# A change to a kernel

A Trainium2 kernel in raw Bass. Each change is traced through the code before it is run; then its result is given, and at the end why.

## The inputs

From the reference program:

~~~python
kernel_name = 'mk_prb_d1_jaxref_r8_6c5516'
~~~

The reference program's inputs, by name, type and shape:

~~~text
L0_attn_hidden_states: float32 [4, 1024, 128]
L0_attn_Wq: float32 [128, 128]
L0_attn_bq: float32 [128]
L0_attn_Wk: float32 [32, 128]
L0_attn_bk: float32 [32]
L0_attn_Wv: float32 [32, 128]
L0_attn_bv: float32 [32]
L0_attn_Wo: float32 [128, 128]
L0_attn_bo: float32 [128]
L0_ffn_w_gate: int32 [384, 128]
L0_ffn_w_up: int32 [384, 128]
L0_ffn_w_down: int32 [128, 384]
~~~

## The kernel

This version passes the check below. Parts that the changes do not touch are left out, as marked.

~~~python
from contextlib import ExitStack
import concourse.bass as bass
from concourse import mybir
F32 = mybir.dt.float32
BF16 = mybir.dt.bfloat16
I32 = mybir.dt.int32
ALU = mybir.AluOpType
ACT = mybir.ActivationFunctionType
AX = mybir.AxisListType
B, T, D = 4, 1024, 128
H, G = 16, 4
HD = D // H
KV = H // G
HID = 384
P = 128
W = 512
NT = T // P
NTT = B * NT
NG = B * KV
PARTS = 3
BLOCKS = ((0, 1), (0, 0), (0, 2), (1, 0), (1, 1), (2, 0))
MAX_ROW = len(BLOCKS) * HD
SCORE_ROW = MAX_ROW + PARTS
E_ROWS = 64
PAIRS = G // 2
NH = T // W
HT = NT // NH
STEPS = NH * NT
HW = W // 2
SLOTS = 2
HU = G * HT * 2
AU = NH * HU
PER = AU // STEPS
LEAD = 48
S_BANKS = 3
RING = 4
FIRST_RING = 3
SG = G * STEPS
CH = T * B // NG
CT = CH // P
FC = HID // P
VC = 32
SCALE = HD ** -0.5
DEQUANT = 1.0 / 127.0
EPS = 1e-5
C_S0, C_Q, C_K = 0, 2 * D, 4 * D
C_V = C_K + 2 * 32
C_O = C_V + 32
C_ALL = C_O + D
B_S0, B_S1, B_Q, B_V = 0, 2, 4, 6
Q_ROWS = P - HD * KV
PROJECTED = (1, 0, 2, 3)
assert len(PROJECTED) == B
PE_XN, PE_S1, PE_V, PE_VT, PE_Q = (3, 5, 7, 9), (11, 13, 15, 17), (19, 21), (23, 24), tuple(range(26, 42, 2))
NEG_BEHIND = HU + 1
MAX, GATE, UP, DOWN, NEG_T, CTX, STAGE, PROJ = "max", "gate", "up", "down", "neg_T", "ctx", "stage", "proj"
JOB_AT = {1: (GATE, 0), 2: (UP, 0), 3: (GATE, 1), 4: (UP, 1), 5: (NEG_T, 1), 6: (GATE, 2), 7: (UP, 2), 8: (CTX, 0),
          10: (DOWN, 0), 11: (DOWN, 1), 13: (NEG_T, 0), 16: (CTX, 1)}
MIDDLE = (GATE, UP, DOWN, PROJ)
OUTS = 2 * B
def output_steps(u):
    return {9: (STAGE, u), 12: (PROJ, 2 * u), 14: (PROJ, 2 * u + 1)}
OUT_AT = {KV * (b + 1) + 1 + h: output_steps(2 * b + h) for b in range(B - 1) for h in range(2)}
OUT_AT[NG - 1] = output_steps(OUTS - 2)
def ahead(jobs):
    return 2 if jobs and jobs[0][0] in MIDDLE else 3
def step_order(g, s):
    units = [(MAX, n) for n in range(PER * s + LEAD, PER * (s + 1) + LEAD) if g < NG - 1 or n < AU]
    jobs = [JOB_AT[s]] if s in JOB_AT and (g < NG - 1 or JOB_AT[s] != (NEG_T, 0)) else []
    jobs += [OUT_AT[g][s]] if g in OUT_AT and s in OUT_AT[g] else []
    n = ahead(jobs)
    return units[:n] + jobs + units[n:]
def group_order(g):
    if g < 0:
        return [(MAX, AU + LEAD + i) for i in range(PER)]
    order = [o for s in range(1, STEPS + (g < NG - 1)) for o in step_order(g, s)]
    if g == NG - 1:
        order += [JOB_AT[STEPS], (STAGE, OUTS - 1), (PROJ, 2 * OUTS - 2), (PROJ, 2 * OUTS - 1)]
    return order
def ring_slots(g):
    return sum(len(group_order(k)) for k in range(g))
def unit(a):
    h, r = divmod(a, AU // NH)
    return h, (1, 0, 3, 2)[r % G], r // (2 * G), r // G % 2
def score_bank(u):
    return u % S_BANKS if u < SG - 1 else 1
def score_before(u):
    return max(v for v in range(-SG, u) if score_bank(v % SG) == score_bank(u))
def attention_swiglu(nc, x, wf, wi, biases, bo, tables, identity, out):
    q_rows = nc.dram_tensor("q_rows", (NG, G, len(BLOCKS), HD, T), BF16, kind="Internal").ap()
    k_rows = nc.dram_tensor("k_rows", (NG, len(BLOCKS), HD, T), BF16, kind="Internal").ap()
    with ExitStack() as ctx:
        def sb(name, shape, dt=F32):
            return ctx.enter_context(nc.sbuf_tensor(name, shape, dt))
        def sem(name):
            return ctx.enter_context(nc.semaphore(name))
        def sems(name, n=2):
            return [sem(f"{name}{i}") for i in range(n)]
        ident = sb("ident", [P, P])
        ident16 = sb("ident16", [P, P], BF16)
# ... lines 101 to 108 left out
        ctx_all = sb("ctx_all", [P, NT, NG, G * HD])
# ... lines 110 to 114 left out
        kc = [sb(f"kc{i}", [P, T], BF16) for i in range(2)]
        probs = sb("probs", [P, SLOTS, G, W])
        acc_sb = sb("acc_sb", [P, NH, W])
# ... lines 118 to 127 left out
        rec = sb("rec", [P, NH, HT, G])
# ... lines 129 to 139 left out
                    for i in range(2))
        part = sb("part", [P, 2, PARTS, T], BF16)
        v_T = sb("v_T", [P, T])
        raw = [sb("raw0", [P, 2, T])[:, :, :],
               xn[:, 0:2, :, :].rearrange("p n t d -> p n (t d)"),
               xn[:, 2:4, :, :].rearrange("p n t d -> p n (t d)"), sb("raw", [P, 2, T])[:, :, :]]
        ctx_T = v_T
        acc_ps = ctx.enter_context(nc.psum_tensor("acc_ps", [P, W], F32))
        banks = ctx.enter_context(nc.psum_tensor("banks", [P, S_BANKS + RING, W], F32))
        s_ps = banks[:, 0:4, :].rearrange("p (n h) w -> p n h w", n=2)
        xnt_banks = (banks[:, 0, :], acc_ps[:, :])
        def bank(slot):
            return banks[:, S_BANKS + (slot + PER) % RING, :]
        def first_bank(slot):
            return banks[:, 4 + (slot - LEAD - 1) % FIRST_RING, :]
        def first_slot(a):
            return a + (a > NEG_BEHIND)
        x_in = sems("x_in", B)
        w_in = sem("w_in")
        const_in = sem("const_in")
        ffn_in = sem("ffn_in")
        ones_set = sem("ones_set")
        ones_done = sem("ones_done")
        stat = sem("stat")
        sd_done = sem("sd_done")
# ... lines 165 to 197 left out
        max_done = sem("max_done")
# ... lines 199 to 204 left out
        exp_done = sem("exp_done")
        pv_done = sem("pv_done")
        acc_copied = sem("acc_copied")
        ffn_up = sem("ffn_up")
        gu_done = sem("gu_done")
        gated_done = sem("gated_done")
        hid_done = sem("hid_done")
        ffn_down = sem("ffn_down")
        y_done = sem("y_done")
        ctx_ps = sem("ctx_ps")
        rec_done = sem("rec_done")
        normed = sem("normed")
        ctx_T_ps = sem("ctx_T_ps")
        ctx_T_done = sem("ctx_T_done")
        o_ps = sem("o_ps")
        o_done = sem("o_done")
        out_stored = sem("out_stored")
        NEG = 4
        NEG_ROWS = PARTS * PAIRS * HT
        Q_STEPS = 7
        DMAS = 16 * 2 * 2
        DMAS_C = 16 * 2 * (NH + 1)
        BLOCK_DMAS = 16 * len(BLOCKS)
        block = ctx.enter_context(nc.Block())
        def context_half(g, h):
            return ctx_all[:, h * HT:(h + 1) * HT, g, :].rearrange("p t (j d) -> p t j d", j=G)
        def normalise(eng, ops, b, done, halves=1):
            for t in range(NT):
                n = b * NT + t
                last = ops.tensor_scalar(xn[:, b, t, :], y_all[:, n, :], rstd[:, n:n + 1], shift[:, n:n + 1],
                                         ALU.mult, ALU.add)
                if (t + 1) % (NT // halves) == 0:
                    last.then_inc(done, 1)
        HALF = [slice(h * W, (h + 1) * W) for h in range(2)]
        @block.sync
        def _(sp):
            for b in range(B):
                sp.dma_start(y_all[:, b * NT:(b + 1) * NT, :],
                             x[b].rearrange("(t p) d -> p t d", p=P)).then_inc(x_in[b], 16)
            def load_k(g, k_buf, loaded):
                for e in range(2):
                    sp.dma_start(k_buf[e * E_ROWS:e * E_ROWS + MAX_ROW, :],
                                 k_rows[g].rearrange("b d t -> (b d) t")).then_inc(loaded, 16)
            def load_q(g, q_buf, loaded):
                for e in range(2):
                    heads = q_rows[g].rearrange("(a e) b d t -> e (b d) a t", e=2)[e]
                    rows = slice(e * E_ROWS, e * E_ROWS + MAX_ROW)
                    if q_buf in qa:
                        sp.dma_start(q_buf[rows, :, :], heads).then_inc(loaded, 16)
                    else:
                        for h in range(NH):
                            sp.dma_start(q_buf[rows, h, :, :], heads[:, :, h * W:(h + 1) * W]).then_inc(loaded, 16)
            def load_parts(g, q_buf, k_buf, loaded):
                load_k(g, k_buf, loaded)
                load_q(g, q_buf, loaded)
            def load_neg(g, h, par):
                sp.wait_ge(neg_T_done, NH * g + h + 1)
                for e in range(2):
                    rows = qc[par][e * E_ROWS + MAX_ROW:e * E_ROWS + SCORE_ROW, h, :, :]
                    sp.dma_start(rows.rearrange("n a c -> n (a c)"),
                                 neg_max_T[e * NEG_ROWS:(e + 1) * NEG_ROWS, :]).then_inc(neg_loaded, 16)
            def store_k(g, rows, slot, n, stored):
                for i, (c, _) in enumerate(BLOCKS):
                    if c == n:
                        sp.dma_start(k_rows[g, i, :, :], part[rows, slot, n, :]).then_inc(stored, 16)
            def store_q(g, rows, slot, n, stored):
                for i, (_, c) in enumerate(BLOCKS):
                    if c == n:
                        sp.dma_start(q_rows[g, :, i, :, :].rearrange("g j d t -> (g j) d t"),
                                     part[rows, slot, n, :]).then_inc(stored, 16)
            ready = (part_hi, part_mid, part_lo)
            for n in range(PARTS):
# ... lines 277 to 289 left out
            def group(g, par, left):
                if left > 1:
                    sp.wait_ge(pv_done, STEPS * g + SLOTS)
                    load_parts(g + 1, qc[1 - par], kc[1 - par], qc_loaded[1 - par])
                load_neg(g, 1, par)
                if g == 0:
                    sp.wait_ge(q_step, Q_STEPS)
                    for n in range(PARTS):
                        store_k(slice(KV, NG), slice(P - Q_ROWS, P), 1, n, k_stored[1])
                        store_q(slice(KV - 1, KV), slice(0, P - Q_ROWS), 1, n, q_stored_too[1])
                if g == 1:
                    sp.wait_ge(k_stored[1], BLOCK_DMAS)
                    sp.wait_ge(q_stored_too[1], BLOCK_DMAS)
                if left > 2:
                    sp.wait_ge(a_ready, AU * (g + 1))
                    load_parts(g + 2, qa[par], ka[par], qa_loaded[par])
                if left > 1:
                    load_neg(g + 1, 0, 1 - par)
            for g in range(NG):
                group(g, g % 2, min(3, NG - g))
            for u in range(2 * OUTS):
                sp.wait_ge(o_done, u + 1)
                sp.dma_start(out[u // 4, (u % 4) * HW:(u % 4 + 1) * HW, :].rearrange("(t p) d -> p t d", p=P),
                             y_all[:, u * HT // 2:(u + 1) * HT // 2, :]).then_inc(out_stored, 16)
            sp.wait_ge(out_stored, 16 * 2 * OUTS)
        @block.gpsimd
        def _(pool):
            for i in range(2):
                for e in range(2):
                    nc.gpsimd.memset(kc[i][e * E_ROWS + 32:(e + 1) * E_ROWS, :], 1.0).then_inc(ones_set, 1)
            pool.wait_ge(ones_set, 4)
            pool.sem_inc(q_stored, 1)
# ... lines 322 to 354 left out
            def by_e(tile):
                return tile.rearrange("p (e c) -> p e c", e=2)
# ... lines 357 to 373 left out
            def copy_v(g, par):
                nc.gpsimd.tensor_copy(v_grp[par][:, :, 0:HD], v_all[:, :, g, :]).then_inc(v_grp_done, 1)
# ... lines 376 to 387 left out
            def later(b):
                split_later(b)
                for i, (_, n) in enumerate(BLOCKS):
                    pool.dma_start(q_rows[b * KV:(b + 1) * KV, :, i, :, :].rearrange("g j d t -> (g j) d t"),
                                   part[:, (b + 1) % 2, n, :]).then_inc(q_dma, 16)
                pool.wait_ge(q_dma, BLOCK_DMAS * b)
                pool.sem_inc(q_stored, 2)
            def hidden(g, c):
                n = FC * g + c
                if c == 0:
                    pool.wait_ge(ffn_down, CT * (g + 1))
                pool.wait_ge(gu_done, 3 * (n + 1))
                nc.gpsimd.tensor_tensor(gated[:, c, :], gu[:, c, 0:CH], gu[:, c, CH:2 * CH],
                                        ALU.mult).then_inc(gated_done, 1)
                pool.wait_ge(gated_done, 2 * n + 1)
                nc.gpsimd.tensor_tensor(th[:, c, :], th[:, c, :], gated[:, c, :], ALU.mult).then_inc(gated_done, 1)
                pool.wait_ge(gated_done, 2 * n + 2)
                nc.gpsimd.tensor_tensor(hid[:, c, :], th[:, c, :], gated[:, c, :], ALU.add).then_inc(hid_done, 1)
            def group(g, par):
                split_max(g, 1)
                for c in range(FC):
                    hidden(g, c)
                if g + 1 < NG:
                    split_max(g + 1, 0)
                if g + 1 < B:
                    later(g + 1)
                if g + 2 < NG:
                    pool.wait_ge(pv_done, STEPS * (g + 1) + SLOTS)
                    copy_v(g + 2, par)
            for g in range(NG):
                group(g, g % 2)
        @block.scalar
        def _(act):
            act.dma_start(ident[:, :], identity).then_inc(w_in, 16)
            act.dma_start(wf_sb[:, :], wf).then_inc(w_in, 16)
            act.dma_start(bias_sb[:, :], biases).then_inc(const_in, 16)
            act.dma_start(rope[:, :, :], tables).then_inc(const_in, 16)
            act.dma_start(bo_sb[:, :], bo.partition_broadcast(P)).then_inc(const_in, 16)
            act.dma_start(wi_sb[:, :], wi).then_inc(ffn_in, 16)
            act.sem_inc(exp_done, G)
            def root(tiles, n):
                act.wait_ge(stat, n)
                nc.scalar.activation(sd[:, tiles], ve[:, tiles], ACT.Sqrt).then_inc(sd_done, 1)
            def copy_xn_T(b):
                for h in range(2):
                    act.wait_ge(xnt_ps, 2 * b + h + 1)
                    nc.scalar.activation(xn_T[:, b * T + h * W:b * T + (h + 1) * W], xnt_banks[h],
                                         ACT.Copy).then_inc(xnt_done, 1)
            def split_high(h):
                act.wait_ge(rope_sum, h + 1)
                nc.scalar.activation(part[:, 0, 0, HALF[h]], rot[:, HALF[h]], ACT.Copy).then_inc(part_hi, 1)
            def split_mid(h):
                act.wait_ge(part_res, h + 1)
                nc.scalar.activation(part[:, 0, 1, HALF[h]], res[:, HALF[h]], ACT.Copy).then_inc(part_mid, 1)
            def copy_later(i, n):
                col = (B_Q if i else B_S1) + n
                act.wait_ge(q_ps, 2 * PROJECTED.index(i) + n + 1)
                nc.scalar.activation(raw[i][:, n, :], s_ps[:, n, :, :].rearrange("p a c -> p (a c)"), ACT.Identity,
                                     bias=bias_sb[:, col:col + 1]).then_inc(raw_done, 1)
            def copy_neg(g, h, ps):
                act.wait_ge(neg_T_ps, NH * g + h + 1)
                nc.scalar.activation(neg_max_T[:, :], ps.bitcast(BF16)[0:PARTS * G * HT, 0:P],
                                     ACT.Copy, scale=-1.0).then_inc(neg_T_done, 1)
            def copy_ctx_T(u, ps):
                if u > 1:
                    act.wait_ge(o_ps, 2 * (u - 1))
                act.wait_ge(ctx_T_ps, u + 1)
                nc.scalar.activation(ctx_T[:, (u % 2) * W:(u % 2 + 1) * W], ps, ACT.Copy).then_inc(ctx_T_done, 1)
            def exps(g, s, heads):
                for j in heads:
                    if j == 0:
                        act.wait_ge(pv_done, STEPS * g + s + 1)
                    act.wait_ge(scores_ready, SG * g + G * s + j + 1)
                    nc.scalar.activation(probs[:, s % SLOTS, j, :], banks[:, score_bank(G * s + j), :], ACT.Exp,
                                         scale=SCALE).then_inc(exp_done, 1)
            root(slice(0, NT), 2 * NT + 1)
            copy_xn_T(0)
            root(slice(NT, 2 * NT), 4 * NT + 2)
            split_high(0)
            split_high(1)
            split_mid(0)
            split_mid(1)
            copy_xn_T(1)
            act.wait_ge(const_in, 48)
            copy_later(1, 0)
            root(slice(2 * NT, NTT), 2 * NTT + 3)
            nc.scalar.preload_act_table(ACT.Exp)
            copy_later(1, 1)
            act.wait_ge(rstd_done, 3)
            for t in range(NT):
                n = (B - 1) * NT + t
                last = nc.scalar.activation(xn[:, B - 1, t, :], y_all[:, n, :], ACT.Identity,
                                            bias=shift[:, n:n + 1], scale=rstd[:, n:n + 1])
            last.then_inc(xn_done_act, 1)
            for b in range(2, B):
                copy_xn_T(b)
            for n in range(2):
                copy_later(0, n)
            act.wait_ge(vt_ps, 1)
            nc.scalar.activation(v_T[:, :], s_ps[:, 0, :, :], ACT.Identity,
                                 bias=bias_sb[:, B_V:B_V + 1]).then_inc(vt_done, 1)
            act.wait_ge(v_ps, 1)
            nc.scalar.activation(v_all[:, :, :, :], s_ps[:, 1, :, :], ACT.Copy).then_inc(v_done, 1)
            for i in PROJECTED[2:]:
                for n in range(2):
                    if (i, n) == (PROJECTED[-1], 0):
                        copy_neg(0, 0, first_bank(NEG_BEHIND + 1))
                    copy_later(i, n)
            act.wait_ge(rope_sum, 2)
            exps(0, 0, range(G))
            def group(g, left):
                slot = ring_slots(g)
                for s in range(1, STEPS + (left > 1)):
                    after = (g + (s + 1) // STEPS, (s + 1) % STEPS)
                    more = s + 1 < STEPS or left > 1
                    todo = step_order(g, s)
                    n_ahead = ahead([o for o in todo if o[0] != MAX])
                    if more:
                        exps(*after, range(n_ahead))
                    for kind, n in todo:
                        if kind == GATE:
                            act.wait_ge(hid_done, FC * g + n + 1)
                            act.wait_ge(ffn_up, 2 * (FC * g + n) + 1)
                            nc.scalar.activation(th[:, n, :], bank(slot)[:, 0:CH], ACT.Tanh,
                                                 scale=0.5).then_inc(gu_done, 1)
                            nc.scalar.activation(gu[:, n, 0:CH], bank(slot)[:, 0:CH], ACT.Copy).then_inc(gu_done, 1)
                        if kind == UP:
                            act.wait_ge(ffn_up, 2 * (FC * g + n) + 2)
                            nc.scalar.activation(gu[:, n, CH:2 * CH], bank(slot)[:, 0:CH],
                                                 ACT.Copy).then_inc(gu_done, 1)
                        if kind == NEG_T:
                            copy_neg(g + 1 - n, n, bank(slot))
                        if kind == STAGE:
                            copy_ctx_T(n, bank(slot))
                        slot += 1
                    if more:
                        exps(*after, range(n_ahead, G))
                    if s % NT == NT - 1:
                        act.wait_ge(pv_done, STEPS * g + s + 1 + SLOTS)
                        nc.scalar.activation(acc_sb[:, s // NT, :], acc_ps[:, :], ACT.Copy).then_inc(acc_copied, 1)
                if left == 1:
                    copy_ctx_T(OUTS - 1, bank(slot + 1))
            exps(0, 1, range(G))
            for g in range(NG):
                group(g, min(3, NG - g))
        @block.vector
        def _(dve):
            dve.sem_inc(normed, 1)
            dve.sem_inc(acc_copied, 1)
            for i in range(2):
                nc.vector.memset(v_grp[i][:, :, :], 0.0)
            nc.vector.memset(neg_max[:, :, :, :], 0.0)
            nc.vector.memset(nought[:, :], 0.0)
            dve.drain()
            for i in range(2):
                nc.vector.memset(v_grp[i][:, :, HD:HD + 1], 1.0).then_inc(ones_done, 1)
            def moments(b, before):
                dve.wait_ge(x_in[b], 16)
                for n in range(b * NT, (b + 1) * NT):
                    nc.vector.bn_stats(stats[:, n, :], y_all[:, n, :]).then_inc(stat, 1)
                dve.wait_ge(stat, before + NT)
                for n in range(b * NT, (b + 1) * NT):
                    nc.vector.bn_aggr(mv[:, n, :], stats[:, n, :]).then_inc(stat, 1)
            def add_eps(tiles, before):
                dve.wait_ge(stat, before)
                nc.vector.tensor_scalar(ve[:, tiles], mv[:, tiles, 1], EPS, None, ALU.add).then_inc(stat, 1)
            def root(tiles, i):
                n = 5 * i
                dve.wait_ge(sd_done, i + 1)
                nc.vector.reciprocal(rc[:, tiles], sd[:, tiles]).then_inc(newton, 1)
                dve.wait_ge(newton, n + 1)
                nc.vector.tensor_tensor(nw[:, tiles], ve[:, tiles], rc[:, tiles], ALU.mult).then_inc(newton, 1)
                dve.wait_ge(newton, n + 2)
                nc.vector.tensor_tensor(nw[:, tiles], nw[:, tiles], rc[:, tiles], ALU.mult).then_inc(newton, 1)
                dve.wait_ge(newton, n + 3)
                nc.vector.tensor_scalar(nw[:, tiles], nw[:, tiles], -0.5, 1.5, ALU.mult, ALU.add).then_inc(newton, 1)
                dve.wait_ge(newton, n + 4)
                nc.vector.tensor_tensor(rstd[:, tiles], nw[:, tiles], rc[:, tiles], ALU.mult).then_inc(newton, 1)
                dve.wait_ge(newton, n + 5)
                nc.vector.scalar_tensor_tensor(shift[:, tiles], mv[:, tiles, 0], -1.0, rstd[:, tiles], ALU.mult,
                                               ALU.mult).then_inc(rstd_done, 1)
            def rotate(h, n):
                dve.wait_ge(proj_ps, 2 * h + n + 1)
                nc.vector.scalar_tensor_tensor((t1, t2)[n][:, HALF[h]], s_ps[:, n, h, :],
                                               bias_sb[:, B_S0 + n:B_S0 + n + 1], rope[:, n, HALF[h]], ALU.add,
                                               ALU.mult).then_inc(rope_mul, 1)
            moments(0, 0)
            add_eps(slice(0, NT), 2 * NT)
# ... lines 576 to 601 left out
            root(slice(2 * NT, NTT), 2)
            nc.vector.tensor_copy(ident16[:, :], ident[:, :]).then_inc(id_done, 1)
            dve.wait_ge(ffn_in, 16)
            for n, scale in ((slice(0, 2 * HID), DEQUANT), (slice(2 * HID, 3 * HID), 0.5 * DEQUANT)):
                nc.vector.tensor_scalar(w_ffn[:, n], wi_sb[:, n], scale, None, ALU.mult).then_inc(w_done, 1)
            def reduce_max(g, a, ps):
                dve.wait_ge(a_ready, AU * g + a + 1)
                h, j, t, k = unit(a % AU)
                col = (j % 2 * PAIRS + j // 2) * HT + t
                nc.vector.tensor_reduce(out=mx[:, h, col, k:k + 1], in_=ps, op=ALU.max,
                                        axis=AX.X).then_inc(max_done, 1)
            def max_rows(g, h):
                dve.wait_ge(max_done, HU * (NH * g + h + 1))
                nc.vector.tensor_tensor(row_max[:, h, :], mx[:, h, :, 0], mx[:, h, :, 1],
                                        ALU.max).then_inc(row_done, 1)
            def maximum(g, a, ps):
                reduce_max(g, a, ps)
                if (a + 1) % HU == 0:
                    half = (a + 1) // HU - 1
                    dve.wait_ge(neg_step, NEG * (NH * g + half - 1))
                    max_rows(g + half // NH, half % NH)
            def split_first(step):
# ... lines 624 to 645 left out
            def add_ffn(g, t, ps):
                dve.wait_ge(bo_added, B)
                dve.wait_ge(ffn_down, CT * (g + 1) + t + 1)
                chunk = y_all[:, CT * g + t, :]
                nc.vector.tensor_tensor(chunk, chunk, ps[:, 0:D], ALU.add).then_inc(y_done, 1)
            def normalise_context(g, h, ps):
                ps = ps.rearrange("p (t j c) -> p t j c", t=HT, j=G)
                dve.wait_ge(ctx_ps, NH * g + h + 1)
                nc.vector.reciprocal(rec[:, h, :, :], ps[:, :, :, HD]).then_inc(rec_done, 1)
                dve.wait_ge(rec_done, NH * g + h + 1)
                nc.vector.tensor_tensor(context_half(g, h), ps[:, :, :, 0:HD],
                                        rec[:, h, :, :].unsqueeze(3).to_broadcast([P, HT, G, HD]),
                                        ALU.mult).then_inc(normed, 1)
            def add_attention(u, ps):
                dve.wait_ge(o_ps, u + 1)
                piece = y_all[:, u * HT // 2:(u + 1) * HT // 2, :]
                nc.vector.tensor_tensor(piece, piece, ps[:, 0:HW].rearrange("p (t d) -> p t d", d=D),
                                        ALU.add).then_inc(o_done, 1)
            def job(g, slot, kind, n):
                ps = bank(slot)
                if kind == DOWN:
                    add_ffn(g, n, ps)
                elif kind == CTX:
                    normalise_context(g, n, ps)
                elif kind == PROJ:
                    add_attention(n, ps)
            def group(g, order):
                for slot, (kind, n) in enumerate(order, ring_slots(g)):
                    if kind == MAX:
                        maximum(g, n, bank(slot))
                    else:
                        job(g, slot, kind, n)
            for i in range(PER):
                maximum(0, LEAD + i, bank(i - PER))
            for g in range(NG):
                group(g, group_order(g))
        @block.tensor
        def _(pe):
# ... lines 684 to 686 left out
            def transpose_xn(b, h):
# ... lines 688 to 699 left out
                for t in range(HT):
                    last = nc.tensor.transpose(xnt_banks[h][:, t * P:(t + 1) * P], xn[:, b, h * HT + t, :],
                                               ident[:, :])
                last.then_inc(xnt_ps, 1)
            def project(c, b, n, h):
                return nc.tensor.matmul(s_ps[:, n, h, :], wf_sb[:, c + n * D:c + (n + 1) * D],
                                        xn_T[:, b * T + h * W:b * T + (h + 1) * W], start=True, stop=True)
            def project_tiles(n, h, columns):
                for b, c in enumerate(columns):
                    last = nc.tensor.matmul(s_ps[32 * b:32 * b + 32, n, h, :], wf_sb[:, c:c + 32],
                                            xn_T[:, b * T + h * W:b * T + (h + 1) * W], start=True, stop=True)
                return last
# ... lines 712 to 720 left out
            for n in range(2):
                pe.wait_ge(rope_mul, 3 + n)
                for h in range(2):
                    last = project(C_Q, 1, n, h)
                last.then_inc(q_ps, 1)
            def max_unit(par, a, ps):
                h, j, t, k = unit(a)
                t += h * HT
                rows = slice(j % 2 * E_ROWS, j % 2 * E_ROWS + MAX_ROW)
                nc.tensor.matmul(ps, qa[par][rows, j // 2, t * P:(t + 1) * P],
                                 ka[par][rows, k * W:(k + 1) * W], start=True, stop=True).then_inc(a_ready, 1)
            def transpose_neg(g, h, ps):
                pe.wait_ge(neg_step, NEG * (NH * g + h + 1))
                nc.tensor.transpose(ps.bitcast(BF16)[0:4 * NEG_ROWS, 0:P],
                                    neg_max[:, :, :, :].rearrange("p e n c -> p (e n c)"), ident16[:, :])\
                    .then_inc(neg_T_ps, 1)
            def scores(g, par, s, j):
                kt, h = s % NT, s // NT
                u = G * s + j
                if kt == 0 and j == 0:
                    pe.wait_ge(neg_loaded, (NH * g + h + 1) * 2 * 16)
                pe.wait_ge(exp_done, SG * g + score_before(u) + 1 + G)
                rows = slice(j % 2 * E_ROWS, j % 2 * E_ROWS + SCORE_ROW)
                nc.tensor.matmul(banks[:, score_bank(u), :], kc[par][rows, kt * P:(kt + 1) * P],
                                 qc[par][rows, h, j // 2, :], start=True, stop=True).then_inc(scores_ready, 1)
            pe.wait_ge(qa_loaded[0], DMAS)
            for a in range(LEAD):
                if a >= FIRST_RING:
                    pe.wait_ge(max_done, a + 1 - FIRST_RING + (NEG_BEHIND < a <= NEG_BEHIND + FIRST_RING))
                if a == NEG_BEHIND + FIRST_RING:
                    pe.wait_ge(neg_T_done, 1)
                max_unit(0, a, first_bank(first_slot(a)))
                if a in PE_XN:
                    transpose_xn(2 + PE_XN.index(a) // 2, PE_XN.index(a) % 2)
                if a in PE_S1:
                    n, h = divmod(PE_S1.index(a), 2)
# ... lines 757 to 760 left out
                    if h == 1:
                        last.then_inc(q_ps, 1)
                if a in PE_V:
                    h = PE_V.index(a)
# ... lines 765 to 767 left out
                    if h == 1:
                        last.then_inc(vt_ps, 1)
                if a in PE_VT:
                    h = PE_VT.index(a)
# ... lines 772 to 777 left out
                    if h == 1:
                        last.then_inc(v_ps, 1)
                if a in PE_Q:
                    b, n, h = 2 + PE_Q.index(a) // 4, PE_Q.index(a) // 2 % 2, PE_Q.index(a) % 2
# ... lines 782 to 787 left out
                    if h == 1:
                        last.then_inc(q_ps, 1)
                if a == NEG_BEHIND:
                    pe.wait_ge(id_done, 1)
                    pe.wait_ge(max_done, a - 1)
                    transpose_neg(0, 0, first_bank(NEG_BEHIND + 1))
            pe.wait_ge(raw_done, 2 * B)
# ... lines 795 to 798 left out
            def weigh(g, par, s):
                kt, h = s % NT, s // NT
                if s == 0:
                    pe.wait_ge(v_grp_done, g + 1)
                if kt == 0:
                    pe.wait_ge(acc_copied, NH * g + h + 1)
                pe.wait_ge(exp_done, SG * g + G * (s + 1) + G)
                for j in range(G):
                    last = nc.tensor.matmul(acc_ps[VC * j:VC * (j + 1), :], v_grp[par][:, kt, :],
                                            probs[:, s % SLOTS, j, :], start=(kt == 0), stop=(kt == NT - 1))
                last.then_inc(pv_done, 1)
            def ffn_in(g, n, c, ps):
                nc.tensor.matmul(ps[:, 0:CH], w_ffn[:, n * HID + c * P:n * HID + (c + 1) * P],
                                 xn_T[:, g * CH:(g + 1) * CH], start=True, stop=True).then_inc(ffn_up, 1)
            def ffn_down_proj(g, t, ps):
                pe.wait_ge(hid_done, FC * (g + 2))
                for c in range(FC):
                    last = nc.tensor.matmul(ps[:, 0:D], hid[:, c, t * P:(t + 1) * P],
                                            w_ffn[:, 2 * HID + c * D:2 * HID + (c + 1) * D],
                                            start=(c == 0), stop=(c == FC - 1))
                last.then_inc(ffn_down, 1)
            def transpose_context(g, h, ps):
                pe.wait_ge(acc_copied, NH * g + h + 2)
                for t in range(HT):
                    last = nc.tensor.transpose(ps[:, t * P:(t + 1) * P], acc_sb[:, h, t * P:(t + 1) * P],
                                               ident[:, :])
                last.then_inc(ctx_ps, 1)
            def transpose_stage(u, ps):
                b, h = u // 2, u % 2
                pe.wait_ge(normed, NH * (KV * b + KV - 1) + h + 2)
                for t in range(HT):
                    last = nc.tensor.transpose(ps[:, t * P:(t + 1) * P],
                                               ctx_all[:, h * HT + t, b * KV:(b + 1) * KV, :]
                                               .rearrange("p g c -> p (g c)"), ident[:, :])
                last.then_inc(ctx_T_ps, 1)
            def project_out(u, ps):
                pe.wait_ge(ctx_T_done, u // 2 + 1)
                for t in range(HT // 2):
                    c = u % 4 * HW + t * P
                    last = nc.tensor.matmul(ps[:, t * D:(t + 1) * D], ctx_T[:, c:c + P], wf_sb[:, C_O:C_O + D],
                                            start=True, stop=True)
                last.then_inc(o_ps, 1)
            def bank_left(g, kind, n):
                if kind == MAX:
                    pe.wait_ge(max_done, AU * g + n + 1)
                elif kind == GATE:
                    pe.wait_ge(gu_done, 3 * (FC * g + n) + 2)
                elif kind == UP:
                    pe.wait_ge(gu_done, 3 * (FC * g + n) + 3)
                elif kind == DOWN:
                    pe.wait_ge(y_done, CT * g + n + 1)
                elif kind == NEG_T:
                    pe.wait_ge(neg_T_done, NH * g + NH * (1 - n) + n + 1)
                elif kind == CTX:
                    pe.wait_ge(normed, NH * g + n + 2)
                elif kind == STAGE:
                    pe.wait_ge(ctx_T_done, n + 1)
                elif kind == PROJ:
                    pe.wait_ge(o_done, n + 1)
            def take(g, par, slot, order, before):
                if slot >= RING:
                    bank_left(g, *order[slot - RING])
                else:
                    bank_left(g - 1, *before[slot - RING])
                kind, n = order[slot]
                ps = bank(ring_slots(g) + slot)
                if kind == MAX:
                    max_unit(par if n < AU else 1 - par, n % AU, ps)
                elif kind == GATE:
                    ffn_in(g, 0, n, ps)
                elif kind == UP:
                    ffn_in(g, 1, n, ps)
                elif kind == DOWN:
                    ffn_down_proj(g, n, ps)
                elif kind == NEG_T:
                    transpose_neg(g + 1 - n, n, ps)
                elif kind == CTX:
                    transpose_context(g, n, ps)
                elif kind == STAGE:
                    transpose_stage(n, ps)
                elif kind == PROJ:
                    project_out(n, ps)
            def next_scores(g, pair, par, s, j):
                s += 1
                if s == STEPS and j == 0:
                    if par == 0:
                        pe.wait_ge(qc_loaded[1], (pair + 1) * DMAS_C)
                    else:
                        pe.wait_ge(qc_loaded[0], (pair + 2) * DMAS_C)
                scores(g + s // STEPS, par if s < STEPS else 1 - par, s % STEPS, j)
            def group(g, pair, par, left):
                order, before = group_order(g), group_order(g - 1)
                slot = 0
                for s in range(1, STEPS + (left > 1)):
                    if PER * s + LEAD == AU and left > 1:
                        if par == 0:
                            pe.wait_ge(qa_loaded[1], (pair + 1) * DMAS)
                        else:
                            pe.wait_ge(qa_loaded[0], (pair + 2) * DMAS)
                    if PER * (s + 1) + LEAD == AU and left > 2:
                        pe.wait_ge(q_stored, pair + 1)
                    todo = step_order(g, s)
                    units = [o for o in todo if o[0] == MAX]
                    more = s + 1 < STEPS or left > 1
                    jobs_at = ahead([o for o in todo if o[0] != MAX]) if units else G - 2
                    for j in range(G):
                        if j == jobs_at:
                            for _ in range(len(todo) - len(units)):
                                take(g, par, slot, order, before)
                                slot += 1
                        if units:
                            take(g, par, slot, order, before)
                            slot += 1
                        if more:
                            next_scores(g, pair, par, s, j)
                    weigh(g + s // STEPS, par if s < STEPS else 1 - par, s % STEPS)
                for slot in range(slot, len(order)):
                    take(g, par, slot, order, before)
            for i in range(PER):
                if i > 0:
                    pe.wait_ge(max_done, LEAD + i - FIRST_RING)
                if i == PER - 1:
                    weigh(0, 0, 0)
# ... lines 922 to 925 left out
_INS = ["x", "wf", "wi", "biases", "bo", "tables", "identity"]
def kernel(**inputs):
# ... lines 928 to 943 left out
    biases = np.stack([np.concatenate([q[:Q_ROWS], k]) for q, k in zip(b_q, b_k)]
                      + [np.concatenate([q[Q_ROWS:]] + [k] * (B - 1)) for q, k in zip(b_q, b_k)]
                      + b_q + [np.tile(bv, B)], axis=1)
    freq = (np.float32(1.0) / np.float32(10000.0) ** (np.arange(0, HD, 2, dtype=np.float32) / np.float32(HD)))
    angle = np.arange(T, dtype=np.float32)[None, :] * freq.astype(np.float32)[:, None]
    cos = np.tile(np.cos(angle), (P // len(freq), 1))
    sin = np.tile(np.concatenate([-np.sin(angle), np.sin(angle)], axis=0), (P // HD, 1))
# ... lines 951 to 957 left out
    aps = [nc.dram_tensor(n, v.shape, mybir.dt.from_np(v.dtype), kind="ExternalInput").ap() for n, v in arrays.items()]
    out = nc.dram_tensor("out_0", (B, T, D), F32, kind="ExternalOutput").ap()
# ... lines 960 to 963 left out
~~~

## The check

Each version is built for the chip and then run in the instruction-level simulator with its race detector on. The run must end, and the outputs must be finite and agree with the reference within bounds. A version can fail by a data race, a semaphore race, a deadlock, NaN or inf, wrong values, a read of memory that it has not written, or a refusal by the build. The simulator fills memory that was never written with NaN and refuses most reads of bytes that still belong to an earlier tile.

## Change 1, to the kernel above

~~~diff
--- before.py
+++ after.py
@@ -54,6 +54,7 @@
 PE_XN, PE_S1, PE_V, PE_VT, PE_Q = (3, 5, 7, 9), (11, 13, 15, 17), (19, 21), (23, 24), tuple(range(26, 42, 2))
 NEG_BEHIND = HU + 1
 MAX, GATE, UP, DOWN, NEG_T, CTX, STAGE, PROJ = "max", "gate", "up", "down", "neg_T", "ctx", "stage", "proj"
+CTX_END, STAGE_END = "ctx_end", "stage_end"
 JOB_AT = {1: (GATE, 0), 2: (UP, 0), 3: (GATE, 1), 4: (UP, 1), 5: (NEG_T, 1), 6: (GATE, 2), 7: (UP, 2), 8: (CTX, 0),
           10: (DOWN, 0), 11: (DOWN, 1), 13: (NEG_T, 0), 16: (CTX, 1)}
 MIDDLE = (GATE, UP, DOWN, PROJ)
@@ -75,17 +76,30 @@
         return [(MAX, AU + LEAD + i) for i in range(PER)]
     order = [o for s in range(1, STEPS + (g < NG - 1)) for o in step_order(g, s)]
     if g == NG - 1:
-        order += [JOB_AT[STEPS], (STAGE, OUTS - 1), (PROJ, 2 * OUTS - 2), (PROJ, 2 * OUTS - 1)]
+        order += [(CTX_END, 0), (CTX_END, 1), (STAGE_END, 0), (STAGE_END, 1), (PROJ, 2 * OUTS - 2), (PROJ, 2 * OUTS - 1)]
     return order
 def ring_slots(g):
     return sum(len(group_order(k)) for k in range(g))
 def unit(a):
     h, r = divmod(a, AU // NH)
     return h, (1, 0, 3, 2)[r % G], r // (2 * G), r // G % 2
-def score_bank(u):
+LAST = (AU - LEAD) // PER - 1
+TAIL_U = G * (LAST + 2)
+def ring_bank(slot):
+    tail = ring_slots(NG - 1) + sum(len(step_order(NG - 1, s)) for s in range(1, LAST + 1))
+    return S_BANKS + ((slot if slot < tail else tail + (slot - tail) % 2) + PER) % RING
+def slot_before(g, slot):
+    base = ring_slots(g)
+    return max(v for v in range(slot - RING, slot) if ring_bank(base + v) == ring_bank(base + slot))
+def score_bank(g, u):
+    if g == NG - 1 and u >= TAIL_U:
+        n = ring_slots(g) + sum(len(step_order(g, s)) for s in range(1, LAST + 1))
+        return (TAIL_U % S_BANKS, ring_bank(n - 2), ring_bank(n - 1), (TAIL_U + 1) % S_BANKS,
+                (TAIL_U + 2) % S_BANKS)[(u - TAIL_U) % (S_BANKS + 2)]
     return u % S_BANKS if u < SG - 1 else 1
-def score_before(u):
-    return max(v for v in range(-SG, u) if score_bank(v % SG) == score_bank(u))
+def score_before(g, u):
+    return max((v for v in range(-SG, u) if score_bank(g + v // SG, v % SG) == score_bank(g, u)
+                and u - v <= S_BANKS + 2), default=None)
 def attention_swiglu(nc, x, wf, wi, biases, bo, tables, identity, out):
     q_rows = nc.dram_tensor("q_rows", (NG, G, len(BLOCKS), HD, T), BF16, kind="Internal").ap()
     k_rows = nc.dram_tensor("k_rows", (NG, len(BLOCKS), HD, T), BF16, kind="Internal").ap()
@@ -149,7 +163,7 @@
         s_ps = banks[:, 0:4, :].rearrange("p (n h) w -> p n h w", n=2)
         xnt_banks = (banks[:, 0, :], acc_ps[:, :])
         def bank(slot):
-            return banks[:, S_BANKS + (slot + PER) % RING, :]
+            return banks[:, ring_bank(slot), :]
         def first_bank(slot):
             return banks[:, 4 + (slot - LEAD - 1) % FIRST_RING, :]
         def first_slot(a):
@@ -219,6 +233,12 @@
         o_ps = sem("o_ps")
         o_done = sem("o_done")
         out_stored = sem("out_stored")
+        end_copied = sem("end_copied")
+        end_ps = sem("end_ps")
+        end_rec = sem("end_rec")
+        end_normed = sem("end_normed")
+        end_T_ps = sem("end_T_ps")
+        end_T_done = sem("end_T_done")
         NEG = 4
         NEG_ROWS = PARTS * PAIRS * HT
         Q_STEPS = 7
@@ -236,6 +256,8 @@
                 if (t + 1) % (NT // halves) == 0:
                     last.then_inc(done, 1)
         HALF = [slice(h * W, (h + 1) * W) for h in range(2)]
+        END = [slice(i * HW, (i + 1) * HW) for i in range(2)]
+        END_T = HT // 2
         @block.sync
         def _(sp):
             for b in range(B):
@@ -458,7 +480,7 @@
                     if j == 0:
                         act.wait_ge(pv_done, STEPS * g + s + 1)
                     act.wait_ge(scores_ready, SG * g + G * s + j + 1)
-                    nc.scalar.activation(probs[:, s % SLOTS, j, :], banks[:, score_bank(G * s + j), :], ACT.Exp,
+                    nc.scalar.activation(probs[:, s % SLOTS, j, :], banks[:, score_bank(g, G * s + j), :], ACT.Exp,
                                          scale=SCALE).then_inc(exp_done, 1)
             root(slice(0, NT), 2 * NT + 1)
             copy_xn_T(0)
@@ -524,9 +546,18 @@
                         exps(*after, range(n_ahead, G))
                     if s % NT == NT - 1:
                         act.wait_ge(pv_done, STEPS * g + s + 1 + SLOTS)
-                        nc.scalar.activation(acc_sb[:, s // NT, :], acc_ps[:, :], ACT.Copy).then_inc(acc_copied, 1)
+                        if more:
+                            nc.scalar.activation(acc_sb[:, s // NT, :], acc_ps[:, :], ACT.Copy).then_inc(acc_copied, 1)
+                        else:
+                            for i in range(2):
+                                nc.scalar.activation(acc_sb[:, s // NT, END[i]], acc_ps[:, END[i]],
+                                                     ACT.Copy).then_inc(end_copied, 1)
                 if left == 1:
-                    copy_ctx_T(OUTS - 1, bank(slot + 1))
+                    act.wait_ge(o_ps, 2 * (OUTS - 2))
+                    for i in range(2):
+                        act.wait_ge(end_T_ps, i + 1)
+                        nc.scalar.activation(ctx_T[:, W + i * HW:W + (i + 1) * HW], bank(slot + 2 + i)[:, 0:HW],
+                                             ACT.Copy).then_inc(end_T_done, 1)
             exps(0, 1, range(G))
             for g in range(NG):
                 group(g, min(3, NG - g))
@@ -656,6 +687,15 @@
                 nc.vector.tensor_tensor(context_half(g, h), ps[:, :, :, 0:HD],
                                         rec[:, h, :, :].unsqueeze(3).to_broadcast([P, HT, G, HD]),
                                         ALU.mult).then_inc(normed, 1)
+            def normalise_end(i, ps):
+                ps = ps[:, 0:HW].rearrange("p (t j c) -> p t j c", t=END_T, j=G)
+                tiles = slice(i * END_T, (i + 1) * END_T)
+                dve.wait_ge(end_ps, i + 1)
+                nc.vector.reciprocal(rec[:, NH - 1, tiles, :], ps[:, :, :, HD]).then_inc(end_rec, 1)
+                dve.wait_ge(end_rec, i + 1)
+                nc.vector.tensor_tensor(context_half(NG - 1, NH - 1)[:, tiles, :, :], ps[:, :, :, 0:HD],
+                                        rec[:, NH - 1, tiles, :].unsqueeze(3).to_broadcast([P, END_T, G, HD]),
+                                        ALU.mult).then_inc(end_normed, 1)
             def add_attention(u, ps):
                 dve.wait_ge(o_ps, u + 1)
                 piece = y_all[:, u * HT // 2:(u + 1) * HT // 2, :]
@@ -667,6 +707,8 @@
                     add_ffn(g, n, ps)
                 elif kind == CTX:
                     normalise_context(g, n, ps)
+                elif kind == CTX_END:
+                    normalise_end(n, ps)
                 elif kind == PROJ:
                     add_attention(n, ps)
             def group(g, order):
@@ -739,9 +781,12 @@
                 u = G * s + j
                 if kt == 0 and j == 0:
                     pe.wait_ge(neg_loaded, (NH * g + h + 1) * 2 * 16)
-                pe.wait_ge(exp_done, SG * g + score_before(u) + 1 + G)
+                if score_before(g, u) is None:
+                    pe.wait_ge(max_done, AU * g + AU - 1 + u - TAIL_U - 1)
+                else:
+                    pe.wait_ge(exp_done, SG * g + score_before(g, u) + 1 + G)
                 rows = slice(j % 2 * E_ROWS, j % 2 * E_ROWS + SCORE_ROW)
-                nc.tensor.matmul(banks[:, score_bank(u), :], kc[par][rows, kt * P:(kt + 1) * P],
+                nc.tensor.matmul(banks[:, score_bank(g, u), :], kc[par][rows, kt * P:(kt + 1) * P],
                                  qc[par][rows, h, j // 2, :], start=True, stop=True).then_inc(scores_ready, 1)
             pe.wait_ge(qa_loaded[0], DMAS)
             for a in range(LEAD):
@@ -831,8 +876,24 @@
                                                ctx_all[:, h * HT + t, b * KV:(b + 1) * KV, :]
                                                .rearrange("p g c -> p (g c)"), ident[:, :])
                 last.then_inc(ctx_T_ps, 1)
+            def transpose_end(i, ps):
+                pe.wait_ge(end_copied, i + 1)
+                for t in range(END_T):
+                    c = i * HW + t * P
+                    last = nc.tensor.transpose(ps[:, t * P:(t + 1) * P], acc_sb[:, NH - 1, c:c + P], ident[:, :])
+                last.then_inc(end_ps, 1)
+            def stage_end(i, ps):
+                pe.wait_ge(end_normed, i + 1)
+                for t in range(END_T):
+                    last = nc.tensor.transpose(ps[:, t * P:(t + 1) * P],
+                                               ctx_all[:, NT - HT + i * END_T + t, NG - KV:NG, :]
+                                               .rearrange("p g c -> p (g c)"), ident[:, :])
+                last.then_inc(end_T_ps, 1)
             def project_out(u, ps):
-                pe.wait_ge(ctx_T_done, u // 2 + 1)
+                if u < 2 * OUTS - 2:
+                    pe.wait_ge(ctx_T_done, u // 2 + 1)
+                else:
+                    pe.wait_ge(end_T_done, u % 2 + 1)
                 for t in range(HT // 2):
                     c = u % 4 * HW + t * P
                     last = nc.tensor.matmul(ps[:, t * D:(t + 1) * D], ctx_T[:, c:c + P], wf_sb[:, C_O:C_O + D],
@@ -851,15 +912,20 @@
                     pe.wait_ge(neg_T_done, NH * g + NH * (1 - n) + n + 1)
                 elif kind == CTX:
                     pe.wait_ge(normed, NH * g + n + 2)
+                elif kind == CTX_END:
+                    pe.wait_ge(end_normed, n + 1)
+                elif kind == STAGE_END:
+                    pe.wait_ge(end_T_done, n + 1)
                 elif kind == STAGE:
                     pe.wait_ge(ctx_T_done, n + 1)
                 elif kind == PROJ:
                     pe.wait_ge(o_done, n + 1)
             def take(g, par, slot, order, before):
-                if slot >= RING:
-                    bank_left(g, *order[slot - RING])
+                last = slot_before(g, slot)
+                if last >= 0:
+                    bank_left(g, *order[last])
                 else:
-                    bank_left(g - 1, *before[slot - RING])
+                    bank_left(g - 1, *before[last])
                 kind, n = order[slot]
                 ps = bank(ring_slots(g) + slot)
                 if kind == MAX:
@@ -874,6 +940,10 @@
                     transpose_neg(g + 1 - n, n, ps)
                 elif kind == CTX:
                     transpose_context(g, n, ps)
+                elif kind == CTX_END:
+                    transpose_end(n, ps)
+                elif kind == STAGE_END:
+                    stage_end(n, ps)
                 elif kind == STAGE:
                     transpose_stage(n, ps)
                 elif kind == PROJ:
~~~

### Trace

1. Hunks.
- New kinds `CTX_END`, `STAGE_END`.
- The last group's tail becomes six slots. New `LAST`, `TAIL_U`, `ring_bank`, `slot_before`. `score_bank` and `score_before` take `g`.
- `bank(slot)` goes through `ring_bank`.
- Six new `end_*` semaphores; `END`, `END_T`.
- Act: `exps` bank; the last `acc_ps` copy is split on `end_copied`; two `ctx_T` copies on `end_T_done`.
- DVE: `normalise_end` (`rec`, `ctx_all`).
- PE: `scores` wait and bank, `transpose_end`, `stage_end`, `project_out` wait, `bank_left`, `take`.

2. Constants. KV=4, NG=16, NT=8, HT=4, STEPS=16, HU=32, AU=64, PER=4, SG=64, HW=256, END_T=2, CT=2, OUTS=8. LAST=16//4-1=3, TAIL_U=20. In g=15, MAX units need n<64, so only s=1..3 (n=52..63) have them. Those steps hold 5 slots each (jobs GATE0, UP0, GATE1), and tail = base+15. In s=3, `ahead`=2, so slots 10..14 are MAX60, MAX61, GATE1, MAX62, MAX63.

3. Ring banks. Let R(x)=3+(base+x)%4, since PER%RING=0. Below the tail `ring_bank` equals the old formula, negative slots included, so groups 0..14 keep their banks and `slot_before` gives slot-4. From local slot 15 the bank alternates A=R(15)=R(11) and B=R(16)=R(12). The scores take R(13) and R(14), which are the other two ring banks. `slot_before(15)`: candidates 11..14, match 11 (MAX61). For 16: candidates 12..15, match 12 (GATE1). From 17 on the match is slot-2. No `max` runs over an empty set.

4. Tail score banks. The tuple is (2, R13, R14, 0, 1), cycled from u=20. Does each bank have its last reader waited for?
- u=20, bank 2: v=17.
- u=21 and u=22: no score used R13 or R14 earlier, so None. The waits are `max_done` ≥ 960+63+21-20-1=1023 and 1024. MAX62's release is AU*g+63=1023 and MAX63's is 1024. These match slots 13 and 14.
- u=23, bank 0: v=18, difference 5, allowed. u=24, bank 1: v=19. From u=25 on, v=u-5.
- u=63: 43%5=3, bank 0, v=58.
For g<15 the new filter keeps differences ≤5: u=63 gives v=61; u=0 gives v=-4 (u=60, bank 0); u=1 gives v=-1; u=2 gives v=-2. All pass the filter. For g=0 the index g-1=-1 is not NG-1 and takes the plain branch. For g=15 and u<20 the same plain values hold.

5. Order on PE around u=21. In s=3, PE issues MAX63 at j=3 and then `next_scores` for u=19. u=20..23 are issued in s=4, after all MAX matmuls. DVE's `reduce_max` of 62 and 63 needs `a_ready` only, and DVE's earlier waits are unchanged. `max_done` reaches 1024, its final value, so both waits can be met without a cycle.

6. Tail slots of g=15: 15 UP1 (s4), 16 NEG_T1 (s5), 17 GATE2, 18 UP2, 19 CTX0 (s8), 20 STAGE6 (s9), 21 DOWN0, 22 DOWN1, 23 PROJ12 (s12), 24 PROJ13 (s14), 25/26 CTX_END, 27/28 STAGE_END, 29/30 PROJ14/15. With distance 2, can a `bank_left` wait on work behind it?
- 17 waits for Act's UP1 copy in s4; 18 waits for `neg_T_done` ≥32 from s5; 19 and 20 wait on `gu_done` from s6 and s7. Act in step s runs `exps` of step s+1 for the first heads, then the job, and needs only PE work of step s. Each release comes from an earlier step.
- 21 waits `normed` ≥32 (DVE CTX0, needing `ctx_ps` from s8). 22 waits `ctx_T_done` ≥7 (Act s9). 23 and 24 wait `y_done` 31 and 32. 25 and 26 wait `o_done` 13 and 14. 27 and 28 wait `end_normed`, 29 and 30 `end_T_done`.
Every release precedes its waiter. The score waits are looser than before (u-5 against u-3).

7. Act slot count. After the loop `slot` = base+25, so `bank(slot + 2 + i)` is 27 and 28, the STAGE_END banks A and B. The columns 0:256 read there are written by `stage_end` (two 128-column transposes) and `end_T_ps` orders them. Destination `ctx_T[:, 512+i*256...]`: its earlier readers are PROJ10 and PROJ11 (u%4=2,3), and `o_ps` ≥12 covers them. `project_out(14)` reads columns 512..768 after `end_T_done` ≥1; `project_out(15)` reads 768..1024 after ≥2. These match.

8. Split accumulator copy. `more` is false only for g=15, s=15. Act waits `pv_done` ≥ 240+15+1+2, unchanged, then copies two halves of `acc_ps`. No other engine touches that bank afterwards, as no `weigh` follows. The dropped `acc_copied` increment (value 33) had one waiter, `transpose_context(15,1)`, which is removed too. The largest remaining waits are `weigh(15,8)` at 32 and CTX0 at 32.

9. Write of `acc_sb[:, 1, :]` against its earlier reader. That reader is `transpose_context(14,1)` on PE, issued in g=14 s16, before the `weigh` whose `pv_done` Act waits on. The Trainium skill, "TensorE: Matmul & The Clock Gate", states that matmuls start and end in program order and that a transpose is a matmul, so `pv_done` covers the read. `transpose_end(i)` reads columns i*256..+256 after `end_copied` ≥ i+1.

10. `normalise_end`. `ps[:, 0:256]` splits as t=2, j=4, c=32; column HD=8 is in range. Each instruction has one PSUM input. `rec[:, 1, tiles]` is written, then `end_rec` guards the same-engine read. Is the overwrite of `rec[:, 1]` ordered after its earlier read in `normalise_context(14,1)`? PE waited on `normed` for that op when reusing its bank in g=15 (`bank_left(g-1, CTX, 1)`, value 31), and `end_ps` comes later from PE. The two halves write disjoint tiles of `rec` and of `ctx_all[:, 4:8, 15]`, which under that name has no earlier reader or writer.

11. `stage_end(i)` reads `ctx_all[:, 4+2i+t, 12:16]`. Group 15 is covered by `end_normed` ≥ i+1. Groups 12..14, half 1, were written by `normalise_context`; PE already waited `normed` ≥32 at slot 20 (NH*15+0+2), which includes 1 + 31 normalisations, through (15,0). The removed wait at 33 belonged to STAGE7. `ctx_T_done` now ends at 7, and its highest waiter is PROJ13 at 13//2+1=7.

12. Bank collisions in the tail. The Trainium skill, "PSUM — Partial Sum Buffer", says two engines on one bank and quadrant collide whatever the columns. A and B alternate: DVE reads A (25) while PE writes B (26); PE writes A (27) only after `end_normed` ≥1; Act reads A until `end_T_done` 1, then PROJ14 writes A; DVE's `add_attention` reads it after `o_ps` 15. GATE2's two Act reads are released at 3n+2, after both. No pair of engines shares a bank unordered.

13. Left-out lines of `kernel` (795–798, 922–925) issue the first scores of group 0; the `scores` signature is unchanged, and what else they call is not printed. Six more semaphores stay small against the 256 on the core, of which some are reserved, and no memory is added.

14. Weighing. No fault is found in the printed lines. The riskiest new access is the score matmul into ring banks R13 and R14 at u=21 and 22, closed by `pe.wait_ge(max_done, AU * g + AU - 1 + u - TAIL_U - 1)`, which gives 1023 and 1024, the releases of MAX62 and MAX63. The forecast is a pass.

Verdict before the run: it passes the check (chance of passing: 84 in 100).

### Result

The version passed the check.

## Why change 1 passed

A near version failed with a data race:

~~~text
PsumBankConflict: PSUM bank conflict (core 0): Activation READ(acc_ps) and the earlier DVE READ(acc_ps) both use PSUM bank 0, partitions 0-31, and nothing orders them: the earlier instruction is DVE instruction #1281 and engine Activation is only synchronized with DVE instructions through #1278.
Prior Instruction I-6534 : DVE TensorCopy wait:S[pv_done]>=258 out=[dt.float32@acc_sb_set+768:[[1024, 128], [1, 256]]] in=[dt.float32@acc_ps_set+256:[[512, 128], [1, 256]]]  update:S[end_copied_too]++1
[cut]
~~~

From that version to this one:

~~~diff
--- before.py
+++ after.py
@@ -235,5 +235,4 @@
         out_stored = sem("out_stored")
         end_copied = sem("end_copied")
-        end_copied_too = sem("end_copied_too")
         end_ps = sem("end_ps")
         end_rec = sem("end_rec")
@@ -551,6 +550,7 @@
                             nc.scalar.activation(acc_sb[:, s // NT, :], acc_ps[:, :], ACT.Copy).then_inc(acc_copied, 1)
                         else:
-                            nc.scalar.activation(acc_sb[:, s // NT, END[0]], acc_ps[:, END[0]],
-                                                 ACT.Copy).then_inc(end_copied, 1)
+                            for i in range(2):
+                                nc.scalar.activation(acc_sb[:, s // NT, END[i]], acc_ps[:, END[i]],
+                                                     ACT.Copy).then_inc(end_copied, 1)
                 if left == 1:
                     act.wait_ge(o_ps, 2 * (OUTS - 2))
@@ -688,7 +688,4 @@
                                         rec[:, h, :, :].unsqueeze(3).to_broadcast([P, HT, G, HD]),
                                         ALU.mult).then_inc(normed, 1)
-            def copy_end():
-                dve.wait_ge(pv_done, STEPS * NG + SLOTS)
-                nc.vector.tensor_copy(acc_sb[:, NH - 1, END[1]], acc_ps[:, END[1]]).then_inc(end_copied_too, 1)
             def normalise_end(i, ps):
                 ps = ps[:, 0:HW].rearrange("p (t j c) -> p t j c", t=END_T, j=G)
@@ -712,6 +709,4 @@
                     normalise_context(g, n, ps)
                 elif kind == CTX_END:
-                    if n == 0:
-                        copy_end()
                     normalise_end(n, ps)
                 elif kind == PROJ:
@@ -883,8 +878,5 @@
                 last.then_inc(ctx_T_ps, 1)
             def transpose_end(i, ps):
-                if i == 0:
-                    pe.wait_ge(end_copied, 1)
-                else:
-                    pe.wait_ge(end_copied_too, 1)
+                pe.wait_ge(end_copied, i + 1)
                 for t in range(END_T):
                     c = i * HW + t * P
~~~

The weakest place is the split copy of the last accumulator. `acc_ps` is [128, 512] fp32, exactly one 2 KiB bank, so `END[0]` and `END[1]` are disjoint columns of the same bank. The Trainium skill, "PSUM — Partial Sum Buffer", states that two engines on one bank and quadrant collide even when both only read and the columns differ. The message applies the same rule.

In the near version, `copy_end` read `acc_ps[:, END[1]]` on DVE. That is I-6534: source offset 256, destination 768 = 512 + 256, wait `pv_done` ≥ 258 = 16·16 + 2. ScalarE's read is the `END[0]` copy, whose wait is 240 + 15 + 1 + 2 = 258; it is the only ScalarE read of `acc_ps` that can come after `pv_done` reaches 258. The same increment released both reads, and neither engine waited on the other.

The passing version issues both halves in the `for i in range(2)` loop on ScalarE, so one engine alone reads the bank. `act.wait_ge(pv_done, STEPS * g + s + 1 + SLOTS)` places the reads after the last `weigh` write, and no `weigh` follows.

Another new exposure is the score matmuls into ring banks at u=21 and 22. The `max_done` waits of 1023 and 1024 close it, since they are the releases of units 62 and 63. A chip run is not run.

The trace in hindsight. Step 8 decided it: "No other engine touches that bank afterwards". Step 14 ranked the ring-bank scores riskiest, while the near version broke at this copy.

Step 6 is false in "needs only PE work of step s": ScalarE's GATE2 job also waits on GpSimd's `hid_done` ≥ 3·15 + 2 + 1 = 48. That wait is unchanged, and the pass shows it is met.

Step 13 guessed that left-out lines "issue the first scores of group 0", and it never counted the semaphores. It also misplaced those lines: they lie in the TensorE block of `attention_swiglu`, not in `kernel`. Step 10's "no earlier reader or writer" rested partly on left-out lines. The pass shows only that the build and the simulator found no fault from them.

To carry over. When the evacuation of a PSUM tile is split into column halves, check whether the halves lie in one bank and quadrant. If they do, either one engine must issue both reads or a semaphore must order the two engines, because a shared wait on the producer orders neither against the other.
